# Message loading in the source-side aggregation block shared between the sync and scalar DMA queues

A Trainium2 kernel in raw Bass, reviewed for correctness before it was run.

## The reference

~~~python
import numpy as np
import jax
import jax.numpy as jnp
def _softmax(x, axis=-1):
    return jax.nn.softmax(x, axis=axis)
def _gelu(x):
    return jax.nn.gelu(x, approximate=True)
def _silu(x):
    return jax.nn.silu(x)
def _sigmoid(x):
    return jax.nn.sigmoid(x)
def _layernorm(x, axis=-1, eps=1e-05):
    m = jnp.mean(x, axis=axis, keepdims=True)
    v = jnp.var(x, axis=axis, keepdims=True)
    return (x - m) / jnp.sqrt(v + eps)
def _scatter_add(tgt, idx, src, axis=0):
    return tgt.at[idx].add(src)
def _segment_sum(src, seg, n):
    return jax.ops.segment_sum(src, seg, n)
kernel_name = 'mk_gnn_preln_d4_gnn_r8_8fc7ff'
def setup_inputs(seed: int=0):
    np.random.seed(seed)
    _w = jnp.asarray
    def _rec_inputs():
        import jax
        import jax.numpy as jnp
        _gk = jax.random.key(seed)
        x = -0.0001006 + 1 * jax.random.normal(jax.random.fold_in(_gk, 1), (12500, 48), jnp.float32)
        src = jax.random.randint(jax.random.fold_in(_gk, 2), (400000,), 0, 12500, jnp.int32)
        dst = jnp.minimum((12500 * jax.random.uniform(jax.random.fold_in(_gk, 3), (400000,)) ** 2.0).astype(jnp.int32), 99999)
        _o = jnp.argsort(dst, stable=True)
        src = src[_o]
        dst = dst[_o]
        edge_attr_40 = jax.random.uniform(jax.random.fold_in(_gk, 13), (400000, 40), jnp.float32, 0.0, 1)
        edge_weight = jax.random.uniform(jax.random.fold_in(_gk, 15), (400000,), jnp.float32, 0.0, 0.999998)
        node_type_119 = jax.random.randint(jax.random.fold_in(_gk, 16), (12500,), 0, 119, jnp.int32)
        node_vec = jax.random.uniform(jax.random.fold_in(_gk, 17), (12500,), jnp.float32, 0.0, 1.49999)
        return (x, src, dst, edge_attr_40, edge_weight, node_type_119, node_vec)
    x, src, dst, edge_attr_40, edge_weight, node_type_119, node_vec = _rec_inputs()
    def _L0_gnn_setup():
        import jax, jax.numpy as jnp
        import numpy as np
        N_NODES = 12500
        N_EDGES = 200000
        D_IN = 48
        D_OUT = 48
        key = jax.random.key(seed)
        k1, k2, k3, k4, k5 = jax.random.split(key, 5)
        x = jax.random.normal(k1, (N_NODES, D_IN), dtype=jnp.float32)
        init_range = np.sqrt(6.0 / (D_IN + D_OUT)).astype(np.float32)
        w = jax.random.uniform(k2, (D_IN, D_OUT), dtype=jnp.float32, minval=-init_range, maxval=init_range)
        b = jnp.zeros((D_OUT,), dtype=jnp.float32)
        edge_src = jax.random.randint(k3, (N_EDGES,), 0, N_NODES, dtype=jnp.int32)
        edge_dst = jax.random.randint(k4, (N_EDGES,), 0, N_NODES, dtype=jnp.int32)
        adj_vals = jax.random.uniform(k5, (N_EDGES,), dtype=jnp.float32)
        return {'x': x, 'w': w, 'b': b, 'edge_src': edge_src, 'edge_dst': edge_dst, 'adj_vals': adj_vals}
    _L0_gnn_all = _L0_gnn_setup()
    _L0_gnn_in = {k: v for k, v in _L0_gnn_all.items() if k in ('w', 'b')}
    del _L0_gnn_all
    def _L1_gnn_setup():
        import jax, jax.numpy as jnp
        import numpy as np
        CUTOFF = 6.0
        LN_EPS = 1e-05
        key = jax.random.key(seed)
        ks = jax.random.split(key, 16)
        N, E, H, R, NEL, G = (6250, 100000, 48, 40, 119, 32)
        inp = {'h': jax.random.normal(ks[0], (N, H), jnp.float32), 'edge_index': jax.random.randint(ks[1], (2, E), 0, N, jnp.int64), 'edge_attr': jax.random.uniform(ks[2], (E, R), jnp.float32), 'distances': jax.random.uniform(ks[3], (E,), jnp.float32) * 7.0, 'atom_z': jax.random.randint(ks[4], (N,), 0, NEL, jnp.int64), 'node_mult': jax.random.uniform(ks[5], (N,), jnp.float32) + 0.5, 'batch': jnp.zeros((N,), jnp.int64), 'W1': jax.random.normal(ks[6], (H, R), jnp.float32) / np.sqrt(R), 'b1': jax.random.normal(ks[7], (H,), jnp.float32) * 0.01, 'W2': jax.random.normal(ks[8], (H, H), jnp.float32) / np.sqrt(H), 'b2': jax.random.normal(ks[9], (H,), jnp.float32) * 0.01, 'emb': jax.random.normal(ks[10], (NEL, G), jnp.float32) * 0.01, 'adaptW': jax.random.normal(ks[11], (G, G), jnp.float32) * 0.01, 'gamma': jnp.ones((H,), jnp.float32), 'beta': jnp.zeros((H,), jnp.float32)}
        return inp
    _L1_gnn_all = _L1_gnn_setup()
    _L1_gnn_in = {k: v for k, v in _L1_gnn_all.items() if k in ('W1', 'b1', 'W2', 'b2', 'emb', 'adaptW', 'gamma', 'beta')}
    del _L1_gnn_all
    def _L2_gnn_setup():
        import jax, jax.numpy as jnp
        import numpy as np
        NUM_LAYERS = 2
        N_NODES = 12500
        N_EDGES = 200000
        D_FEAT = 48
        def spmm(edge_index, edge_weight, x, n):
            src, dst = (edge_index[0], edge_index[1])
            msgs = x[src] * edge_weight[:, None]
            return jax.ops.segment_sum(msgs, dst, num_segments=n)
        key = jax.random.key(seed)
        k1, k2, k3 = jax.random.split(key, 3)
        features = jax.random.normal(k1, (N_NODES, D_FEAT), dtype=jnp.float32)
        edge_weight = jax.random.uniform(k2, (N_EDGES,), dtype=jnp.float32)
        edge_index = jax.random.randint(k3, (2, N_EDGES), 0, N_NODES, dtype=jnp.int64)
        return {'features': features, 'edge_weight': edge_weight, 'edge_index': edge_index}
    _L2_gnn_all = _L2_gnn_setup()
    _L2_gnn_in = {k: v for k, v in _L2_gnn_all.items() if k in ()}
    del _L2_gnn_all
    def _L3_gnn_setup():
        import jax, jax.numpy as jnp
        import numpy as np
        N_NODES = 6250
        N_EDGES = 200000
        D_IN = 48
        D_OUT = 48
        K = 4
        key = jax.random.key(seed)
        k1, k2, k3, k4, k5 = jax.random.split(key, 5)
        x = jax.random.normal(k1, (N_NODES, D_IN), dtype=jnp.float32)
        edge_index = jax.random.randint(k2, (2, N_EDGES), 0, N_NODES, dtype=jnp.int64)
        weight = jax.random.normal(k3, (K, D_IN, D_OUT), dtype=jnp.float32) * (1.0 / np.sqrt(D_IN))
        bias = jax.random.normal(k4, (D_OUT,), dtype=jnp.float32) * 0.01
        return {'x': x, 'edge_index': edge_index, 'weight': weight, 'bias': bias}
    _L3_gnn_all = _L3_gnn_setup()
    _L3_gnn_in = {k: v for k, v in _L3_gnn_all.items() if k in ('weight', 'bias')}
    del _L3_gnn_all
    return {'x': x, 'src': src, 'dst': dst, 'edge_attr_40': edge_attr_40, 'edge_weight': edge_weight, 'node_type_119': node_type_119, 'node_vec': node_vec, 'L0_gnn_w': _L0_gnn_in['w'], 'L0_gnn_b': _L0_gnn_in['b'], 'L1_gnn_W1': _L1_gnn_in['W1'], 'L1_gnn_b1': _L1_gnn_in['b1'], 'L1_gnn_W2': _L1_gnn_in['W2'], 'L1_gnn_b2': _L1_gnn_in['b2'], 'L1_gnn_emb': _L1_gnn_in['emb'], 'L1_gnn_adaptW': _L1_gnn_in['adaptW'], 'L1_gnn_gamma': _L1_gnn_in['gamma'], 'L1_gnn_beta': _L1_gnn_in['beta'], 'L3_gnn_weight': _L3_gnn_in['weight'], 'L3_gnn_bias': _L3_gnn_in['bias']}
def reference(x, src, dst, edge_attr_40, edge_weight, node_type_119, node_vec, L0_gnn_w, L0_gnn_b, L1_gnn_W1, L1_gnn_b1, L1_gnn_W2, L1_gnn_b2, L1_gnn_emb, L1_gnn_adaptW, L1_gnn_gamma, L1_gnn_beta, L3_gnn_weight, L3_gnn_bias):
    import jax
    import jax.numpy as jnp
    def _L0_gnn_ref(x, w, b, edge_src, edge_dst, adj_vals):
        import jax, jax.numpy as jnp
        import numpy as np
        N_NODES = 12500
        N_EDGES = 200000
        D_IN = 48
        D_OUT = 48
        xw = jnp.matmul(x, w)
        msgs = adj_vals[:, None] * xw[edge_src]
        agg = jax.ops.segment_sum(msgs, edge_dst, num_segments=N_NODES)
        return jax.nn.relu(agg + b)
    def _L1_gnn_ref(h, edge_index, edge_attr, distances, atom_z, node_mult, batch, W1, b1, W2, b2, emb, adaptW, gamma, beta):
        import jax, jax.numpy as jnp
        import numpy as np
        CUTOFF = 6.0
        LN_EPS = 1e-05
        src, dst = (edge_index[0], edge_index[1])
        N = h.shape[0]
        gate = jax.nn.silu(edge_attr @ W1.T + b1) @ W2.T + b2
        ei = emb[atom_z[src]]
        ej = emb[atom_z[dst]]
        adapt_logit = jnp.sum(ei * (ej @ adaptW.T), axis=-1, keepdims=True)
        gate = gate + adapt_logit
        cw = jnp.where(distances < CUTOFF, 0.5 * (jnp.cos(jnp.pi * distances / CUTOFF) + 1.0), 0.0)
        mj = node_mult[dst]
        msg = gate * h[dst] * (cw * mj)[:, None]
        agg = jax.ops.segment_sum(msg, src, num_segments=N)
        tot = jax.ops.segment_sum(mj, src, num_segments=N)
        agg = agg / jnp.clip(tot, 1e-08, None)[:, None]
        x = h + agg
        mu = jnp.mean(x, axis=-1, keepdims=True)
        var = jnp.mean(jnp.square(x - mu), axis=-1, keepdims=True)
        return (x - mu) / jnp.sqrt(var + LN_EPS) * gamma + beta
    def _L2_gnn_ref(features, edge_weight, edge_index):
        import jax, jax.numpy as jnp
        import numpy as np
        NUM_LAYERS = 2
        N_NODES = 12500
        N_EDGES = 200000
        D_FEAT = 48
        def spmm(edge_index, edge_weight, x, n):
            src, dst = (edge_index[0], edge_index[1])
            msgs = x[src] * edge_weight[:, None]
            return jax.ops.segment_sum(msgs, dst, num_segments=n)
        n = features.shape[0]
        scale = 1.0 / (NUM_LAYERS + 1)
        avg = features * scale
        x = features
        for _ in range(NUM_LAYERS):
            x = spmm(edge_index, edge_weight, x, n)
            avg = avg + x * scale
        return avg
    def _L3_gnn_ref(x, edge_index, weight, bias):
        import jax, jax.numpy as jnp
        import numpy as np
        N_NODES = 6250
        N_EDGES = 200000
        D_IN = 48
        D_OUT = 48
        K = 4
        n = x.shape[0]
        row, col = (edge_index[0], edge_index[1])
        ew = (row != col).astype(x.dtype)
        deg = jax.ops.segment_sum(ew, row, num_segments=n)
        dis = jnp.where(deg > 0, jax.lax.rsqrt(deg), 0.0)
        w = -dis[row] * ew * dis[col]
        def prop(h):
            return jax.ops.segment_sum(w[:, None] * h[row], col, num_segments=n)
        tx0 = x
        out = tx0 @ weight[0]
        tx1 = prop(x)
        out = out + tx1 @ weight[1]
        for k in range(2, weight.shape[0]):
            tx2 = 2.0 * prop(tx1) - tx0
            out = out + tx2 @ weight[k]
            tx0, tx1 = (tx1, tx2)
        return out + bias
    edge_index = jnp.stack([src, dst])
    batch0 = jnp.zeros((12500,), jnp.int32)
    h = jnp.maximum(_layernorm(x, axis=-1), 0.0)
    x = x + _L0_gnn_ref(h, L0_gnn_w, L0_gnn_b, src, dst, edge_weight)
    h = jnp.maximum(_layernorm(x, axis=-1), 0.0)
    x = x + _L1_gnn_ref(h, edge_index, edge_attr_40, edge_weight, node_type_119, node_vec, batch0, L1_gnn_W1, L1_gnn_b1, L1_gnn_W2, L1_gnn_b2, L1_gnn_emb, L1_gnn_adaptW, L1_gnn_gamma, L1_gnn_beta)
    h = jnp.maximum(_layernorm(x, axis=-1), 0.0)
    x = x + _L2_gnn_ref(h, edge_weight, edge_index)
    h = jnp.maximum(_layernorm(x, axis=-1), 0.0)
    x = x + _L3_gnn_ref(h, edge_index, L3_gnn_weight, L3_gnn_bias)
    return x
_drawn_inputs = setup_inputs
def setup_inputs(seed=0):
    import zlib
    import numpy as np
    out = dict(_drawn_inputs(seed))
    spreads = {'L0_gnn_b': (0.0, 0.319), 'L1_gnn_gamma': (1.0, 0.2), 'L1_gnn_beta': (0.0, 0.544)}
    factors = {'edge_attr_40': 8.0,
     'node_vec': 8.0,
     'L1_gnn_b1': 8.0,
     'L1_gnn_b2': 8.0,
     'L1_gnn_emb': 8.0,
     'L1_gnn_adaptW': 8.0,
     'L3_gnn_bias': 8.0}
    for name, (base, spread) in spreads.items():
        noise = np.random.default_rng([zlib.crc32(name.encode()), seed]).standard_normal(out[name].shape)
        drawn = base * np.exp(spread * noise) if base else spread * noise
        out[name] = jnp.asarray(drawn.astype(out[name].dtype))
    for name, factor in factors.items():
        out[name] = (out[name] * factor).astype(out[name].dtype)
    return out
~~~

## The kernel before

This version passed the check below.

Parts that the change does not touch are left out, as marked.

~~~python
from contextlib import ExitStack
from math import pi
import concourse.bass as bass
from concourse import mybir
F32, I32, BF16 = mybir.dt.float32, mybir.dt.int32, mybir.dt.bfloat16
ALU, ACT, AX = mybir.AluOpType, mybir.ActivationFunctionType, mybir.AxisListType
DVE_ENGINE, PE_ENGINE = mybir.EngineType.DVE, mybir.EngineType.PE
P = 128
RING = 5
K = 5
U = RING * K
EW, DREL, IDX, EW3, SWIN, SREL, DWIN, CW = range(8)
NF = 8
CUTOFF = 6.0
LN_EPS = 1e-5
OUT_OF_BOUNDS = 4.0e6
def ceil_div(a, b):
    return -(-a // b)
class Chain:
    def __init__(self, engine, sem, start=0):
        self.engine, self.sem, self.n = engine, sem, start
    def __call__(self, ins):
# ... lines 23 to 27 left out
    def step(self, ins):
        self(ins)
        self.done()
def lone_wait(engine, sem, value):
    engine.wait_ge(sem, value)
    engine.nop(nofuse=True)
def turns(engine, n, body):
    body(0, True)
    with engine.Fori(1, n) as i:
        body(i, False)
def gnn_kernel(nc, x, src, dst, edge_attr, edge_weight, node_type, node_vec, w0, b0, w1, b1, w2, b2,
               emb, adapt, gamma, beta, cheb, cheb_bias, out):
    N, D = x.shape
    E, R = edge_attr.shape
    NT, G = emb.shape
    NCHEB = cheb.shape[0]
    W = ceil_div(N, P)
    TAIL = N - (W - 1) * P
    EC = E // P
    ET = EC // U
    QC = ceil_div(E + W * (P - 1), P * U) * U
    QT = QC // U
    SB = 4
    SR = 2 * RING
    SG = ceil_div(ceil_div(E + W * (SB * P - 1), SB * P), SR) * SR
    ST = SG // SR
    SROWS = SG * SB * P
    REC = R + NF
    MSG = D + 4
    TOT, DEG, MREL = D, D + 1, D + 2
    AC = D + 2
    T0 = D + G
    HV = D + G + 1
    assert E == ET * P * U and R + NF == 48 and NF == 8 and W <= P and K * W <= 512
    ctx = ExitStack()
    def scoped(stack, name, shape, dt):
        return stack.enter_context(nc.sbuf_tensor(name, shape, dt))
    def sb(name, shape, dt=F32):
        return scoped(ctx, name, shape, dt)
    def sem(name):
        return ctx.enter_context(nc.semaphore(name))
    def sems(name):
        return [sem(f"{name}{g}") for g in range(RING)]
    rec_dram = nc.dram_tensor("records_by_dst", [QC * P, REC], F32).ap()
    PAD = ceil_div(SROWS // P, ET)
    msg_dram = nc.dram_tensor("messages_by_src", [P * PAD * ET, MSG], F32).ap()
    pad_view = msg_dram.rearrange("(p n) f -> p (n f)", p=P)
    u_dram = nc.dram_tensor("src_embedding_of_edges", [P, QC * G], F32).ap()
    tab0_dram = nc.dram_tensor("table_first", [P * W, T0], F32).ap()
    tab_dram = nc.dram_tensor("table", [P * W, D], F32).ap()
    types_dram = nc.dram_tensor("table_types", [NT, 2 * G], F32).ap()
    with ctx:
# ... lines 80 to 116 left out
        with ExitStack() as s0:
# ... lines 118 to 151 left out
            ps = [s0.enter_context(nc.psum_tensor(f"ps0_{b}", [P, 512], F32)) for b in range(8)]
            NIN = 12 + 4 + 2
            full = (W - 1) * P
            with nc.Block() as block:
# ... lines 156 to 208 left out
                def _(sp):
# ... lines 210 to 233 left out
                    with sp.Fori(0, per) as n:
                        sp.dma_start(view[:, bass.ds(n * (25 * REC), 25 * REC)],
                                     fill[:, :, :].rearrange("p a b -> p (a b)")).then_inc(s_fill, 16)
                @block.gpsimd
# ... lines 238 to 251 left out
            with nc.Block() as block:
                @block.vector
                def _(dve):
# ... lines 255 to 261 left out
                    with dve.Fori(1, W) as w:
                        dve.wait_ge(v, w + (c.n - 1))
                        dve.tensor_scalar(junk_v, emeta[:, :, DWIN], iota[:, bass.ds(w, 1)], None,
                                          ALU.is_ge, ALU.add, accum_out=ge_d[:, bass.ds(w, 1)]).then_inc(v, 1)
                    c.n += W - 1
                    c.done()
                    keep(c)
                @block.scalar
                def _(act):
                    act.activation(wf2, emeta[:, :, SWIN], ACT.Sign, bias=near[:, 0:1], scale=1.0,
                                   accum_out=ge_s[:, 0:1]).then_inc(s_ge, 1)
                    with act.Fori(1, W) as w:
                        act.wait_ge(s_ge, w)
                        act.activation(wf2, emeta[:, :, SWIN], ACT.Sign, bias=near[:, bass.ds(w, 1)],
                                       scale=1.0, accum_out=ge_s[:, bass.ds(w, 1)]).then_inc(s_ge, 1)
                    act.wait_ge(s_ge, W)
                @block.tensor
# ... lines 279 to 372 left out
        with ExitStack() as s1:
            recb = scoped(s1, "recb", [P, RING, K, REC], F32)
            row_i = scoped(s1, "row_i", [P, RING, K], I32)
            ps_free = s1.enter_context(nc.psum_tensor("ps1_free", [P, 512], F32))
            free = ps_free[:, 0:K * W].rearrange("p (k w) -> p k w", k=K)
            fill_msg = scoped(s1, "fill_msg", [P, PAD, MSG], F32)
            ld, put = sems("s1_attr"), sems("s1_put")
            meta, oh, rk = (sem(f"s1_{n}") for n in ("meta", "onehot", "rank"))
            attr = edge_attr.rearrange("(p n) f -> p n f", p=P)
# ... lines 382 to 389 left out
            with nc.Block() as block:
                @block.sync
                def _(sp):
                    def turn(i, first):
                        for g in range(RING):
                            if not first:
                                sp.wait_ge(put[g], i * (16 * K))
                            sp.dma_start(recb[:, g, :, 0:R],
                                         attr[:, bass.ds(i * U + g * K, K), :]).then_inc(ld[g], 16)
                        sp.dma_start(pad_view[:, bass.ds(i * (PAD * MSG), PAD * MSG)],
                                     fill_msg[:, :, :].rearrange("p a b -> p (a b)")).then_inc(s_pad, 16)
                    turns(sp, ET, turn)
                    sp.wait_ge(s_pad, 16 * ET)
                @block.scalar
                def _(act):
                    def turn(i, first):
                        for g in range(RING):
                            if not first:
                                act.wait_ge(put[g], i * (16 * K))
                            act.copy(recb[:, g, :, R:REC],
                                     emeta[:, bass.ds(i * U + g * K, K), :]).then_inc(meta, 1)
                    turns(act, ET, turn)
                @block.vector
                def _(dve):
# ... lines 414 to 425 left out
                    def turn(i, first):
                        for g in range(RING):
# ... lines 428 to 434 left out
                            elif not first:
                                finish(i - 1, RING - 1)
                    turns(dve, ET, turn)
                    finish(ET - 1, RING - 1)
                    c.n = base + 2 * RING * ET
                    keep(c)
                @block.tensor
                def _(pe):
                    rank_start(pe, free, run_d[0:1, :])
                    def turn(i, first):
                        for g in range(RING):
                            pe.wait_ge(oh, i * RING + (g + 1))
                            if g or not first:
                                lone_wait(pe, v, i * (2 * RING) + (base_v + 2 * g - 1))
                                rank_rest(pe, free, onehot_w[:, (g - 1) % RING, :, :])
                            rank_before(pe, free, onehot_w[:, g, :, :]).then_inc(rk, 1)
                    turns(pe, ET, turn)
                @block.gpsimd
                def _(pool):
                    def turn(i, first):
                        for g in range(RING):
                            lone_wait(pool, v, i * (2 * RING) + (base_v + 2 * g + 2))
                            lone_wait(pool, ld[g], i * 16 + 16)
                            for k in range(K):
                                pool.indirect_dma_start(
                                    rec_dram, bass.IndirectOffsetOnAxis(ap=row_i[:, g, k:k + 1], axis=0),
                                    recb[:, g, k, :], None).then_inc(put[g], 16)
                    turns(pool, ET, turn)
                    for g in range(RING):
                        pool.wait_ge(put[g], ET * 16 * K)
        edges.close()
        X = sb("X", [P, W, D])
# ... lines 467 to 523 left out
        PW = 7
        PT = W // (2 * PW)
# ... lines 526 to 528 left out
        def project(rows_of, matrix, put):
            base = PT * n_pj[0]
            n_pj[0] += 1
            with ExitStack() as s:
                stage = scoped(s, f"stage{n_pj[0]}", [P, 2, PW, D], F32)
                lhs = scoped(s, f"lhs{n_pj[0]}", [D, 2, PW * P], F32)
                pst = s.enter_context(nc.psum_tensor(f"pst{n_pj[0]}", [P, 2, 1024], F32))
                pso = s.enter_context(nc.psum_tensor(f"pso{n_pj[0]}", [P, 2, 512], F32))
                with nc.Block() as block:
                    @block.scalar
                    def _(act):
                        def turn(i, first):
                            for q in range(2):
                                if not first:
                                    act.wait_ge(pj["trans"][q], i + base)
                                act.copy(stage[:, q, :, :], rows_of[:, bass.ds((i * 2 + q) * PW, PW), :]
                                         ).then_inc(pj["stage"][q], 1)
                                act.wait_ge(pj["trans"][q], i + (base + 1))
                                if not first:
                                    act.wait_ge(pj["prod"][q], i + base)
                                act.copy(lhs[:, q, :], pst[0:D, q, 0:PW * P]).then_inc(pj["lhs"][q], 1)
                        turns(act, PT, turn)
                    @block.tensor
                    def _(pe):
                        def turn(i, first):
                            for q in range(2):
                                pe.wait_ge(pj["stage"][q], i + (base + 1))
                                if not first:
                                    lone_wait(pe, pj["lhs"][q], i + base)
                                for n in range(PW):
                                    last = pe.transpose(pst[0:D, q, n * P:(n + 1) * P], stage[:, q, n, :],
# ... lines 560 to 568 left out
                                last.then_inc(pj["prod"][q], 1)
                        turns(pe, PT, turn)
                    @block.vector
                    def _(dve):
                        def turn(i, first):
                            for q in range(2):
                                dve.wait_ge(pj["prod"][q], i + (base + 1))
                                put(dve, pso[:, q, 0:PW * D].rearrange("p (w f) -> p w f", w=PW),
                                    (i * 2 + q) * PW).then_inc(pj["out"][q], 1)
                        turns(dve, PT, turn)
        full = (W - 1) * P
        meta = sb("meta", [P, QC, 4])
        hv_scope = ExitStack()
        hv = scoped(hv_scope, "hv", [P, W, HV], F32)
        with ExitStack() as s2:
# ... lines 584 to 593 left out
            def types_of_nodes(pool):
                for w in range(W):
                    pool.indirect_dma_start(
                        uv[:, w, :], None, types_dram,
                        bass.IndirectOffsetOnAxis(ap=types_i[:, w:w + 1], axis=0)).then_inc(s_uvg, 16)
                pool.wait_ge(s_uvg, 16 * W)
            def steps(node, c, dve):
# ... lines 601 to 606 left out
            node_block(steps, types_of_nodes,
                       before=[(X[:, 0:W - 1, :], x[0:full].rearrange("(w p) f -> p w f", p=P)),
                               (X[0:TAIL, W - 1, :], x[full:N])])
            project(h, w0_sb[:, :], lambda dve, of, w: dve.tensor_copy(tab0[:, bass.ds(w, PW), 0:D], of))
            node_block(lambda node, c, dve: node.store(
                tab0_dram.rearrange("(p w) f -> p (w f)", p=P), tab0[:, :, :].rearrange("p w f -> p (w f)")))
# ... lines 613 to 617 left out
        def windows(engine_type, row, at, count):
            return nc.values_load_multi_w_load_instructions(
                row[0:1, bass.ds(at, count)], engines=(engine_type,), min_val=0, max_val=W - 1,
                skip_runtime_bounds_check_because="windows are counted below W")[1]
        def propagate(table, width, weight, acc, first_layer):
# ... lines 623 to 626 left out
            with ExitStack() as s:
# ... lines 628 to 631 left out
                sums = s.enter_context(nc.psum_tensor(f"sums{n}", [P, RING, 512], F32))
                acc_flat = acc[:, :, :].rearrange("p w f -> p (w f)")
                if first_layer:
                    pad = scoped(s, "pad", [P, K], F32)
                    rank_sum = scoped(s, "rank_sum", [P, K], F32)
                    ps_free = s.enter_context(nc.psum_tensor("free_src", [P, 512], F32))
                    free = ps_free[:, 0:K * W].rearrange("p (k w) -> p k w", k=K)
                    ld, us = sems("fields_load"), sems("types_save")
                    woh, rk = sem("windows_onehot"), sem("windows_rank")
                    u_view = u_dram.rearrange("p (n f) -> p n f", f=G)
# ... lines 642 to 654 left out
                with nc.Block() as block:
                    if first_layer:
                        @block.sync
                        def _(sp):
                            def load(i, g):
                                sp.dma_start(fields[:, g, :, :],
                                             rec_view[:, bass.ds(i * U + g * K, K), R:REC]).then_inc(ld[g], 16)
                            def load_next(i, g):
                                lone_wait(sp, v, v_at(i, g, per))
                                lone_wait(sp, pg_st, (i + 1) * RING + (base * RING + g + 1 - RING))
                                load(i + 1, g)
                            def turn(i, first, last):
                                for g in range(RING):
                                    lone_wait(sp, pg_dma[g], (i + (base + 1)) * (16 * K))
                                    sp.dma_start(u_view[:, bass.ds(i * U + g * K, K), :],
                                                 gath[:, g, :, D:T0]).then_inc(us[g], 16)
                                    if g and not last:
# ... lines 672 to 683 left out
                    def _(act):
                        def turn(i, first):
                            for g in range(RING):
                                at = bass.ds(i * U + g * K, K)
                                if not first:
                                    act.wait_ge(pg_dma[g], (i + base) * (16 * K))
                                if first_layer:
                                    act.wait_ge(ld[g], i * 16 + 16)
                                    act.copy(meta[:, at, :], fields[:, g, :, 0:4])
                                    act.copy(idx_s[:, g, :], fields[:, g, :, IDX]).then_inc(pg_st, 1)
                                else:
# ... lines 695 to 697 left out
                                    act.copy(idx_s[:, g, :], meta[:, at, IDX]).then_inc(pg_st, 1)
                        turns(act, QT, turn)
                    @block.gpsimd
                    def _(pool):
                        def turn(i, first):
                            for g in range(RING):
                                lone_wait(pool, pg_st, i * RING + (base * RING + g + 1))
                                if not first:
                                    lone_wait(pool, pg_mm, i * RING + (base * RING + g + 1 - RING))
                                    if first_layer:
                                        lone_wait(pool, us[g], i * 16)
                                for k in range(K):
                                    pool.indirect_dma_start(
                                        gath[:, g, k, :], None, table,
                                        bass.IndirectOffsetOnAxis(ap=idx_s[:, g, k:k + 1], axis=0)
                                    ).then_inc(pg_dma[g], 16)
                        turns(pool, QT, turn)
                    @block.vector
                    def _(dve):
                        def finish(i, g):
                            ws = windows(DVE_ENGINE, win_d, i * U + g * K, K)
                            n = 0
                            if first_layer:
# ... lines 721 to 728 left out
                                dve.wait_ge(v, v_at(i, g, 2))
                                dve.tensor_tensor(src_row[:, bass.ds(i * U + g * K, K)], rank_sum[:, :], pad[:, :],
                                                  ALU.add).then_inc(v, 1)
                            dve.wait_ge(pg_mm, i * RING + (base * RING + g + 1))
                            for k in range(K):
                                to = acc_flat[:, bass.ds(ws[k] * D, D)]
                                dve.wait_ge(v, v_at(i, g, n + k))
                                dve.tensor_tensor(to, to, sum_of(g)[:, k * D:(k + 1) * D], ALU.add).then_inc(v, 1)
                        def turn(i, first):
                            for g in range(RING):
                                if first_layer:
                                    dve.wait_ge(ld[g], i * 16 + 16)
                                else:
                                    dve.wait_ge(pg_st, i * RING + (base * RING + g + 1))
# ... lines 743 to 756 left out
                                elif not first:
                                    finish(i - 1, RING - 1)
                        turns(dve, QT, turn)
                        finish(QT - 1, RING - 1)
                        vn[0] = b_v + per * RING * QT
                    @block.tensor
                    def _(pe):
                        if first_layer:
                            rank_start(pe, free, run_s[0:1, :])
                        def turn(i, first):
                            for g in range(RING):
                                if first_layer:
                                    pe.wait_ge(woh, i * RING + (g + 1))
                                    if g or not first:
                                        lone_wait(pe, v, v_at(i, g, 1 - per))
                                        rank_rest(pe, free, onehot_w[:, (g - 1) % RING, :, :])
                                    rank_before(pe, free, onehot_w[:, g, :, :]).then_inc(rk, 1)
# ... lines 774 to 780 left out
                                last.then_inc(pg_mm, 1)
                        turns(pe, QT, turn)
        with ExitStack() as s3:
            acc = scoped(s3, "acc0", [P, W, D], F32)
# ... lines 785 to 793 left out
        with ExitStack() as s4:
# ... lines 795 to 800 left out
            PAIRS = ceil_div(K, 2)
# ... lines 802 to 808 left out
            ps_oht = s4.enter_context(nc.psum_tensor("ps_oht", [P, K * P], BF16))
            ps_at = s4.enter_context(nc.psum_tensor("ps_at", [P, 512], F32))
            ps_h1 = s4.enter_context(nc.psum_tensor("ps_h1", [P, 512], F32))
            ps_gate = s4.enter_context(nc.psum_tensor("ps_gate", [P, 512], F32))
            ps_hv = s4.enter_context(nc.psum_tensor("ps_hv", [P, 2, 512], F32))
            ld, ldu, put = sems("l1_load"), sems("l1_types"), sems("l1_put")
            ohb, tr, cp, st, h1s, si, hvs, gt = (
                sem(f"l1_{n}") for n in ("onehot", "trans", "copied", "staged", "hidden", "silu", "dstrow", "gate"))
# ... lines 817 to 833 left out
            with nc.Block() as block:
                @block.sync
                def _(sp):
                    def turn(i, first):
                        for g in range(RING):
                            if not first:
                                lone_wait(sp, v, v_at(i - 1, g, per))
                                lone_wait(sp, st, i * RING + (g + 1 - RING))
                                lone_wait(sp, tr, i * RING + (g + 1 - RING))
                            at = bass.ds(i * U + g * K, K)
                            sp.dma_start(recl[:, g, :, :], rec_view[:, at, :]).then_inc(ld[g], 16)
                            sp.dma_start(ul[:, g, :, :], u_view[:, at, :]).then_inc(ldu[g], 16)
                    turns(sp, QT, turn)
                @block.scalar
                def _(act):
# ... lines 849 to 852 left out
                    def turn(i, first):
                        for g in range(RING):
                            if not first:
                                act.wait_ge(put[g], i * (16 * K))
                                act.wait_ge(gt, i * RING + (g + 1 - RING))
                            act.wait_ge(ld[g], i * 16 + 16)
                            act.copy(row_s[:, g, :], src_row[:, bass.ds(i * U + g * K, K)])
                            act.copy(msgs[:, g, :, DEG], recl[:, g, :, R + EW3])
                            act.copy(msgs[:, g, :, MREL], recl[:, g, :, R + SREL]).then_inc(st, 1)
# ... lines 862 to 867 left out
                            act.copy(oht[:, g, :, :].rearrange("p k e -> p (k e)"),
                                     ps_oht[:, :]).then_inc(cp, 1)
                    turns(act, QT, turn)
                    hidden(QT - 1, RING - 1)
                @block.tensor
                def _(pe):
                    def transposes(i, first, g):
                        pe.wait_ge(ohb, i * RING + (g + 1))
                        if g:
                            lone_wait(pe, cp, i * RING + g)
                        elif not first:
                            lone_wait(pe, cp, i * RING)
                        for k in range(K):
                            pe.transpose(ps_oht[:, k * P:(k + 1) * P], oh_b[:, g, k, :], ident_b[:, :])
# ... lines 882 to 896 left out
                    def products(i, first, g):
                        ws = windows(PE_ENGINE, win_d, i * U + g * K, K)
                        if g >= 2:
                            lone_wait(pe, v, v_at(i, g - 2, per))
                        elif not first:
                            lone_wait(pe, v, v_at(i - 1, RING - 1 - g, per))
                        for k in range(K):
                            last = pe.matmul(ps_hv[:, g % 2, k * HV:(k + 1) * HV], oht[:, g, k, :],
                                             hv_flat[:, bass.ds(ws[k] * HV, HV)], start=True, stop=True)
                        last.then_inc(hvs, 1)
                        if g:
                            lone_wait(pe, v, v_at(i, g - 1, per))
                        elif not first:
                            lone_wait(pe, v, v_at(i - 1, RING - 1, per))
                        lone_wait(pe, si, i * RING + (g + 1))
                        for n in range(PAIRS):
                            m = min(2, K - 2 * n)
# ... lines 914 to 916 left out
                    def turn(i, first):
                        for g in range(RING):
# ... lines 919 to 922 left out
                            if before:
                                products(*before)
                    turns(pe, QT, turn)
                    hidden(QT - 1, False, RING - 1)
                    products(QT - 1, False, RING - 1)
                @block.vector
                def _(dve):
                    def bc(a, n):
                        return a.unsqueeze(2).to_broadcast([P, K, n])
                    def finish(i, g):
                        hvg = ps_hv[:, g % 2, 0:K * HV].rearrange("p (k f) -> p k f", k=K)
                        dve.wait_ge(hvs, i * RING + (g + 1))
                        dve.wait_ge(ldu[g], i * 16 + 16)
                        dve.wait_ge(v, v_at(i, g, 0))
                        dve.tensor_tensor(uxv[:, :, :], hvg[:, :, D:D + G], ul[:, g, :, :], ALU.mult)
                        dve.tensor_tensor(scale[:, :], hvg[:, :, D + G], recl[:, g, :, R + CW],
                                          ALU.mult).then_inc(v, 1)
                        dve.wait_ge(v, v_at(i, g, 1))
                        dve.tensor_reduce(logit[:, :], uxv[:, :, :], AX.X, ALU.add).then_inc(v, 1)
                        dve.wait_ge(gt, i * RING + (g + 1))
                        dve.wait_ge(v, v_at(i, g, 2))
                        dve.tensor_tensor(gate_s[:, :, :], ps_gate[:, 0:K * D].rearrange("p (k f) -> p k f", k=K),
                                          bc(logit[:, :], D), ALU.add).then_inc(v, 1)
                        dve.wait_ge(v, v_at(i, g, 3))
                        dve.tensor_tensor(gate_s[:, :, :], gate_s[:, :, :], hvg[:, :, 0:D], ALU.mult).then_inc(v, 1)
                        dve.wait_ge(v, v_at(i, g, 4))
                        dve.tensor_tensor(msgs[:, g, :, 0:D], gate_s[:, :, :], bc(scale[:, :], D),
                                          ALU.mult).then_inc(v, 1)
                        dve.tensor_copy(msgs[:, g, :, TOT], hvg[:, :, D + G]).then_inc(v, 1)
                    def turn(i, first):
                        for g in range(RING):
                            dve.wait_ge(ld[g], i * 16 + 16)
                            if not first:
                                dve.wait_ge(tr, i * RING + (g + 1 - RING))
                            for k in range(K):
                                last = dve.tensor_scalar(oh_b[:, g, k, :], iota_b[:, :],
                                                         recl[:, g, k, R + DREL:R + DREL + 1], None, ALU.is_equal)
                            last.then_inc(ohb, 1)
                            if g >= 2:
                                finish(i, g - 2)
                            elif not first:
                                finish(i - 1, RING - 2 + g)
                    turns(dve, QT, turn)
                    finish(QT - 1, RING - 2)
                    finish(QT - 1, RING - 1)
                    vn[0] = b_v + per * RING * QT
                @block.gpsimd
                def _(pool):
                    last_row = pool.to_reg(SROWS - 1)
                    def turn(i, first):
                        for g in range(RING):
                            lone_wait(pool, st, i * RING + (g + 1))
                            lone_wait(pool, v, v_at(i, g, per))
                            for k in range(K):
                                pool.indirect_dma_start(
                                    msg_dram, bass.IndirectOffsetOnAxis(ap=row_s[:, g, k:k + 1], axis=0),
                                    msgs[:, g, k, :], None, bounds_check=last_row,
                                    oob_is_err=False).then_inc(put[g], 16)
                    turns(pool, QT, turn)
                    for g in range(RING):
                        pool.wait_ge(put[g], QT * 16 * K)
        rows_scope.close()
        with ExitStack() as s5:
            acc = scoped(s5, "acc1", [P, W, AC], F32)
            with ExitStack() as s6:
                ml = scoped(s6, "ml", [P, SR, SB, MSG], F32)
                onehot = scoped(s6, "onehot_src", [P, SR, SB, P], F32)
                sums = s6.enter_context(nc.psum_tensor("sums_src", [P, RING, 512], F32))
                ld = [sem(f"src_load{g}") for g in range(SR)]
                ohs, mm = sem("src_onehot"), sem("src_sum")
                acc_flat = acc[:, :, :].rearrange("p w f -> p (w f)")
                msg_view = msg_dram[0:SROWS, :].rearrange("(n p k) f -> p n (k f)", p=P, k=SB)
                with nc.Block() as block:
                    @block.vector
                    def _(dve):
                        c = chain(dve)
                        c.step(dve.memset(acc_flat, 0.0))
                        keep(c)
                b_v6 = vn[0]
                def v_at6(i, g, k):
                    return i * SR + (b_v6 + g + k)
                with nc.Block() as block:
                    @block.sync
                    def _(sp):
                        def turn(i, first):
                            for g in range(SR):
                                if not first:
                                    lone_wait(sp, mm, i * SR + (g + 1 - SR))
                                sp.dma_start(ml[:, g, :, :].rearrange("p k f -> p (k f)"),
                                             msg_view[:, bass.ds(i * SR + g, 1), :].rearrange("p a f -> p (a f)")
                                             ).then_inc(ld[g], 16)
                        turns(sp, ST, turn)
                    @block.vector
                    def _(dve):
                        def finish(i, g, w):
                            dve.wait_ge(mm, i * SR + (g + 1))
                            dve.wait_ge(v, v_at6(i, g, 0))
                            to = acc_flat[:, bass.ds(w * AC, AC)]
                            dve.tensor_tensor(to, to, sums[:, g % RING, 0:AC], ALU.add).then_inc(v, 1)
                        def turn(i, first):
                            for g in range(SR):
                                dve.wait_ge(ld[g], i * 16 + 16)
                                if not first:
                                    dve.wait_ge(mm, i * SR + (g + 1 - SR))
                                for k in range(SB):
                                    last = dve.tensor_scalar(onehot[:, g, k, :], iota[:, :],
                                                             ml[:, g, k, MREL:MREL + 1], None, ALU.is_equal)
                                last.then_inc(ohs, 1)
                                if g == 0:
                                    ws = ([None] * 2 + list(windows(DVE_ENGINE, win_s, 0, RING - 2)) if first
                                          else windows(DVE_ENGINE, win_s, i * SR - 2, RING))
                                elif g == RING:
                                    ws = windows(DVE_ENGINE, win_s, i * SR + (RING - 2), RING)
                                if g >= 2:
                                    finish(i, g - 2, ws[g % RING])
                                elif not first:
                                    finish(i - 1, SR - 2 + g, ws[g])
                        turns(dve, ST, turn)
                        ws = windows(DVE_ENGINE, win_s, SG - 2, 2)
                        for k in range(2):
                            finish(ST - 1, SR - 2 + k, ws[k])
                        vn[0] = b_v6 + SG
                    @block.tensor
                    def _(pe):
                        def turn(i, first):
                            for g in range(SR):
                                pe.wait_ge(ohs, i * SR + (g + 1))
                                if not first or g >= RING:
                                    pe.wait_ge(v, v_at6(i, g - RING, 1))
                                for k in range(SB):
                                    last = pe.matmul(sums[:, g % RING, 0:AC], onehot[:, g, k, :], ml[:, g, k, 0:AC],
                                                     start=(k == 0), stop=(k == SB - 1))
                                last.then_inc(mm, 1)
                        turns(pe, ST, turn)
            square = scoped(s5, "square1", [P, W, D], F32)
            t = scoped(s5, "t1", [P, W, D], F32)
            def row_of(k):
                return rows[:, k, :].unsqueeze(1).to_broadcast([P, W, D])
            def steps(node, c, dve):
                c.step(dve.tensor_scalar(var[:, :], acc[:, :, TOT], 1e-8, None, ALU.max))
                c.step(dve.reciprocal(var[:, :], var[:, :]))
                c.step(dve.tensor_tensor(t[:, :, :], acc[:, :, 0:D], over_features(var[:, :]), ALU.mult))
                c.step(dve.tensor_tensor(t[:, :, :], t[:, :, :], hv[:, :, 0:D], ALU.add))
                node.layernorm(t[:, :, :], t[:, :, :], square[:, :, :], False)
                c.step(dve.tensor_tensor(t[:, :, :], t[:, :, :], row_of(GAMMA), ALU.mult))
                c.step(dve.tensor_tensor(t[:, :, :], t[:, :, :], row_of(BETA), ALU.add))
                c.step(dve.tensor_tensor(X[:, :, :], X[:, :, :], t[:, :, :], ALU.add))
                c.step(dve.tensor_scalar(dis[:, :], acc[:, :, DEG], 1.0, None, ALU.max))
                node.sqrt(dis[:, :])
                c.step(dve.reciprocal(dis[:, :], dis[:, :]))
                c.step(dve.scalar_tensor_tensor(out=dis[:, :], in0=acc[:, :, DEG], scalar=0.0, in1=dis[:, :],
                                                op0=ALU.is_gt, op1=ALU.mult))
            node_block(steps)
        hv_scope.close()
        tab_view = tab_dram.rearrange("(p w) f -> p (w f)", p=P)
        def flat(a):
            return a[:, :, :].rearrange("p w f -> p (w f)")
        acc = sb("acc", [P, W, D])
        ta = sb("ta", [P, W, D])
        tb = sb("tb", [P, W, D])
        third = 1.0 / 3.0
        def steps(node, c, dve):
            node.layernorm(ta[:, :, :], X[:, :, :], tb[:, :, :], True)
            node.store(tab_view, flat(ta))
            c.step(dve.scalar_tensor_tensor(out=X[:, :, :], in0=ta[:, :, :], scalar=third, in1=X[:, :, :],
                                            op0=ALU.mult, op1=ALU.add))
        node_block(steps)
        for layer in range(2):
            propagate(tab_dram, D, EW, acc, False)
            def steps(node, c, dve):
                if layer == 0:
                    node.store(tab_view, flat(acc))
# ... lines 1095 to 1097 left out
        def add_to_x(dve, of, w):
            at = X[:, bass.ds(w, PW), :]
            return dve.tensor_tensor(at, at, of, ALU.add)
        def steps(node, c, dve):
# ... lines 1102 to 1134 left out
_INS = ["x", "src", "dst", "edge_attr_40", "edge_weight", "node_type_119", "node_vec", "L0_gnn_w", "L0_gnn_b",
        "L1_gnn_W1", "L1_gnn_b1", "L1_gnn_W2", "L1_gnn_b2", "L1_gnn_emb", "L1_gnn_adaptW", "L1_gnn_gamma",
        "L1_gnn_beta", "L3_gnn_weight", "L3_gnn_bias"]
def kernel(**inputs):
# ... lines 1139 to 1144 left out
    for name in _INS:
        a = _np.ascontiguousarray(inputs[name])
        arrays[f"in_{name}"] = a
        args.append(nc.dram_tensor(f"in_{name}", a.shape, _mybir.dt.from_np(a.dtype), kind="ExternalInput").ap())
    shape = inputs["x"].shape
    args.append(nc.dram_tensor("out_0", shape, _mybir.dt.float32, kind="ExternalOutput").ap())
# ... lines 1151 to 1154 left out
~~~

## The change

The source-side sum streams blocks of messages from DRAM into a ten-slot ring and reduces them with one-hot matmuls. All ring loads used to be issued by the sync engine; the loader becomes a helper, `load_messages(queue, slots)`, that sync runs for the even slots and the otherwise idle scalar engine runs for the odd slots. Each slot keeps its own load semaphore and the same wait on `mm` before it is refilled. The aim is to halve the issue work per sequencer so that the vector and tensor engines wait less for messages.

~~~diff
--- before.py
+++ after.py
@@ -1001,18 +1001,23 @@
                 b_v6 = vn[0]
                 def v_at6(i, g, k):
                     return i * SR + (b_v6 + g + k)
                 with nc.Block() as block:
+                    def load_messages(queue, slots):
+                        def turn(i, first):
+                            for g in slots:
+                                if not first:
+                                    lone_wait(queue, mm, i * SR + (g + 1 - SR))
+                                queue.dma_start(ml[:, g, :, :].rearrange("p k f -> p (k f)"),
+                                                msg_view[:, bass.ds(i * SR + g, 1), :].rearrange("p a f -> p (a f)")
+                                                ).then_inc(ld[g], 16)
+                        turns(queue, ST, turn)
                     @block.sync
                     def _(sp):
-                        def turn(i, first):
-                            for g in range(SR):
-                                if not first:
-                                    lone_wait(sp, mm, i * SR + (g + 1 - SR))
-                                sp.dma_start(ml[:, g, :, :].rearrange("p k f -> p (k f)"),
-                                             msg_view[:, bass.ds(i * SR + g, 1), :].rearrange("p a f -> p (a f)")
-                                             ).then_inc(ld[g], 16)
-                        turns(sp, ST, turn)
+                        load_messages(sp, range(0, SR, 2))
+                    @block.scalar
+                    def _(act):
+                        load_messages(act, range(1, SR, 2))
                     @block.vector
                     def _(dve):
                         def finish(i, g, w):
                             dve.wait_ge(mm, i * SR + (g + 1))
~~~

## The check

The check is the build for the chip, then a run in the instruction-level simulator with its race detector on. The run must end, and the outputs must be finite and agree with the reference within bounds. The ways it can end:

A. it passes
B. a data race: two accesses to the same memory (SBUF, PSUM or DRAM) that nothing orders, a PSUM bank conflict among them
C. a semaphore race: a wait that different increments can meet, or an increment or clear that is not ordered with a wait and can change what the wait sees
D. deadlock or hang: instructions wait on each other for ever, whether the build finds the cycle, the simulator stops, or the run times out
E. NaN or inf turns up in an output or on the way
F. wrong values: finite, but they differ from the reference by more than the check allows
G. a read of memory that was never written or still holds another tile's data, or an access out of bounds
H. the build refuses the kernel: no space, an operand or instruction that the hardware rules do not allow, or a check of the builder such as low-precision accumulation
I. the chip stops the program with an error

## The review, before the run

The change touches one block. The buffer at risk is `ml`, the semaphores are `ld[g]` and `mm`, and the DRAM source is `msg_dram`.

**Slot coverage.** SR is 2 * RING = 10. `range(0, SR, 2)` gives 0, 2, 4, 6, 8 and `range(1, SR, 2)` gives 1, 3, 5, 7, 9. Every slot is loaded once per trip by exactly one queue. A `range` can be walked twice, so the peeled trip and the `Fori` body see the same slots.

**Refill of `ml[g]`.** The readers are the vector engine (`ml[:, g, k, MREL:MREL + 1]`) and the tensor engine (`ml[:, g, k, 0:AC]`). Before the refill in trip i, the queue waits for `mm >= i*10 + g - 9`, which is (i-1)*10 + g + 1. That is the increment on the last matmul of slot g in trip i-1. The tensor engine started those matmuls after `pe.wait_ge(ohs, ...)`, and `ohs` follows the vector reads in order, so one wait covers both readers. The vector engine had waited for the previous load on `ld[g]`, so the two DMA writes to the slot are ordered too. The scalar queue has its own copy of this wait and needs nothing from sync.

**`ld[g]`.** One queue increments a given semaphore. The next increment of 16 is issued only after the earlier one was consumed, so two loads never fill one count together. The Trainium skill's DMA page warns about that case, and about completion order across DMAs; one semaphore per slot answers both.

**Counts.** W = 98. SG: (400000 + 98*511)/512 rounds up to 880, a multiple of 10, so ST = 88. Each `ld[g]` ends at 1408, and the last vector wait is 87*16 + 16 = 1408. `mm` ends at 880. The last refill waits for 870, and the last `finish` waits for 880.

**Deadlock.** The scalar queue can run ahead of or behind sync, and loads can land out of order. The vector engine still takes slots in order. Loads of trip i depend only on matmuls of trip i-1, and those depend on loads of trip i-1 and on vector additions lagging two slots. The first ten loads wait for nothing. There is no cycle, and neither queue waits for the other.

**First loads on the scalar queue.** They write `ml` over memory that the previous stage freed, and read `msg_dram`, without a wait. Sync did the same before, so it rests on the join between blocks. The gpsimd body ends with `pool.wait_ge(put[g], QT * 16 * K)`, the fill ended with `sp.wait_ge(s_pad, 16 * ET)`, and the `memset` block lies between. The scalar engine already relies on that join elsewhere: in `project` its first copy reads `rows_of`, written in an earlier block, with no wait. Its own work from the message stage is finished there as well.

**After the block.** Neither queue waits for its last loads, but the vector engine waits on every `ld[g]`, and it is the engine that reuses the space for `square1` and `t1`.

**Build rules.** A plain copy from the scalar queue is allowed: the Trainium skill's DMA page lists ACT beside SP as a hardware descriptor queue. There is no cast, transpose or PSUM operand. A load has 128 partitions with one 832-byte run each, far below the descriptor limit. `Fori` and register-valued waits already run on the scalar engine; its new uses are the `nop` in `lone_wait` and the register-valued DRAM offset in `dma_start`. Five slots need no more registers than sync needed for ten.

**Numerics and PSUM.** Matmul order, `sums` banks and the additions into `acc` are unchanged, so the values are the same.

The place that deserves the least trust is the unguarded first trip of the scalar queue, with its dependence on the block join; second is the dynamic DMA on that engine at build. Both are supported by existing uses.

Chances: A 94%, B 2%, C 1%, D 1%, E 0.2%, F 0.4%, G 0.4%, H 0.8%, I 0.2%.

Forecast: A

## The result

The version passed the check.

## Why

The change alters who issues each load of `ml`, but the conditions under which a load may start or be used stay the same. The version passed with the race detector on.

**One writer per slot.** `load_messages(sp, range(0, SR, 2))` and `load_messages(act, range(1, SR, 2))` split the ten slots into five and five with no overlap. Had both calls kept `range(SR)`, `ld[g]` would have grown by 32 per trip. The first vector wait, `dve.wait_ge(ld[g], i * 16 + 16)`, could then be met by a mixture of two loads, and two writes to one slot would have had no order. That variant was not run.

**Refill of a slot.** `lone_wait(queue, mm, i * SR + (g + 1 - SR))` still uses the global slot number and the full stride SR. For i = 1 and g = 1 it asks for 2, the count after the matmuls of slot 1 in the first trip. `mm` counts all ten slots, so a threshold rescaled to five slots per queue would soon have been too low and the refill could have overtaken its readers (not run). The vector reads are covered through `pe.wait_ge(ohs, i * SR + (g + 1))`: the tensor engine cannot raise `mm` for a slot before the vector engine has raised `ohs` for it.

**Completion of a load.** Each slot has its own semaphore, and its next load is issued only after the previous count was consumed. The two queues may therefore finish in any order. With one load semaphore per queue, increments of several loads in flight could have met a wait meant for an earlier one (not run).

**Totals.** With SG = 880 and ST = 88, `ld[g]` reaches 88 * 16 = 1408, which is the vector engine's last wait. `mm` reaches 880, and the last refill asks for only 870.

**Both passes over the slots.** `turns` calls the body once for the peeled trip and once inside `Fori`. A `range` can be walked twice. A one-shot iterator would have been empty the second time, and the vector engine would have waited for 32 on a semaphore stuck at 16 (not run).

**Progress.** Neither queue waits directly for the other; each depends on the other's earlier loads through `mm`. In the first trip no load waits, and afterwards each load's wait asks only for matmuls of earlier trips.

**First trip on the scalar queue.** These loads have no wait and depend on the join between blocks. The message stores end at `pool.wait_ge(put[g], QT * 16 * K)`, the fill ends at `sp.wait_ge(s_pad, 16 * ET)`, and a `memset` block follows. The earlier version's sync loads depended on the same join and passed.

The evidence does not settle whether the change saves any time. The code of the block join is not printed, so its working is inferred from the two passes and from `project`, where the scalar engine's first copy reads `rows_of` without a wait.

## On a chip

The pass covers ordering and values in the simulator; no chip run is shown, so the time gained is open. The Trainium skill's page "DMA: Bandwidth & Descriptors" states that the sync and scalar queues run on the same 16 DMA engines, so the split should save issue time only. The same page supports the ordering used here, because it takes the full count of 16 as the proof that a load has landed.

## The review in hindsight

The review was right, and the deciding step was the refill argument. It worked `mm >= i*10 + g - 9` out to the last matmul of the same slot one trip earlier, then followed `ohs` back so that this one wait covered both readers. Together with one issuer per `ld[g]`, that closes the race on a refilled slot and the semaphore race on `ld[g]` without any assumption about the order of the two queues.

One sentence claims more than the printed code shows. "Both are supported by existing uses" includes a `dma_start` with a register-valued offset on the scalar engine, yet a few lines earlier the review itself lists that as a new use there. No printed line of the earlier version shows the scalar engine issuing a DMA. The support was a rule about hardware queues plus sync's use of the same call, and only the check confirmed it. The small chance left for a refused build reflected that uncertainty better than the sentence did.

## What to carry to other kernels

When the loads of a ring are divided between two issuing engines, check that the slot sets are disjoint and complete, that each slot's semaphore has one issuer, and that every reuse wait still counts in the units of the shared counter. Then check that no reader relies on loads of different slots landing in order. Look separately at the first trip of the newly added engine, because its unguarded accesses depend on whatever joins the preceding blocks.
